# Rescheduling of the end-of-sequence norm and output projection, and of the normed FFN input's transpose and split, across TensorE, ScalarE and VectorE

A Trainium2 kernel in raw Bass, reviewed for correctness before it was run.

## The reference

~~~python
import numpy as np
import jax
import jax.numpy as jnp
def _softmax(x, axis=-1):
    return jax.nn.softmax(x, axis=axis)
def _gelu(x):
    return jax.nn.gelu(x, approximate=True)
def _silu(x):
    return jax.nn.silu(x)
def _sigmoid(x):
    return jax.nn.sigmoid(x)
def _layernorm(x, axis=-1, eps=1e-05):
    m = jnp.mean(x, axis=axis, keepdims=True)
    v = jnp.var(x, axis=axis, keepdims=True)
    return (x - m) / jnp.sqrt(v + eps)
def _scatter_add(tgt, idx, src, axis=0):
    return tgt.at[idx].add(src)
def _segment_sum(src, seg, n):
    return jax.ops.segment_sum(src, seg, n)
kernel_name = 'mk_seq_preln_d1_jaxref_r8_23dd58'
def setup_inputs(seed: int=0):
    np.random.seed(seed)
    _w = jnp.asarray
    def _L0_attn_setup():
        import jax, jax.numpy as jnp
        import numpy as np
        D_MODEL = 128
        D_INNER = 256
        N_HEADS = 8
        HEAD_DIM = D_INNER // N_HEADS
        D_STATE = 64
        CHUNK = 64
        D_CONV = 4
        EPS = float(np.finfo(np.float32).eps)
        PROJ_OUT = 2 * D_INNER + 2 * N_HEADS * D_STATE + N_HEADS
        def rmsnorm(x, w):
            return x * jax.lax.rsqrt(jnp.mean(x * x, axis=-1, keepdims=True) + EPS) * w
        def ssd_scan(x, dt, B_in, C_in, A_log):
            Bz, S, H, P = x.shape
            N = B_in.shape[-1]
            nc = S // CHUNK
            A = -jnp.exp(A_log)
            resh = lambda t: jnp.moveaxis(t.reshape((Bz, nc, CHUNK) + t.shape[2:]), 1, 0)
            xs = (resh(x), resh(dt), resh(B_in), resh(C_in))
            mask = jnp.tril(jnp.ones((CHUNK, CHUNK), bool))
            h0 = jnp.zeros((Bz, H, P, N), jnp.float32)
            def step(h, inp):
                x_c, dt_c, B_c, C_c = inp
                lcs = jnp.cumsum(dt_c * A, axis=1)
                lcsT = jnp.transpose(lcs, (0, 2, 1))
                diff = lcsT[:, :, :, None] - lcsT[:, :, None, :]
                M = jnp.exp(jnp.where(mask, diff, -jnp.inf))
                G = jnp.einsum('blhn,bihn->bhli', C_c, B_c)
                intra = jnp.einsum('bhli,bihp->blhp', M * G, x_c)
                inter = jnp.einsum('blh,blhn,bhpn->blhp', jnp.exp(lcs), C_c, h)
                total_decay = jnp.exp(lcsT[:, :, -1])
                h_new = total_decay[:, :, None, None] * h + jnp.einsum('bhl,blhp,blhn->bhpn', M[:, :, -1, :], x_c, B_c)
                return (h_new, intra + inter)
            _, ys = jax.lax.scan(step, h0, xs)
            return jnp.moveaxis(ys, 0, 1).reshape(Bz, S, H, P)
        key = jax.random.key(seed)
        ks = jax.random.split(key, 8)
        hidden = jax.random.normal(ks[0], (2, 512, D_MODEL), jnp.float32)
        w_in_proj = 0.02 * jax.random.normal(ks[1], (D_MODEL, PROJ_OUT), jnp.float32)
        conv_w = 0.2 * jax.random.normal(ks[2], (D_INNER, 1, D_CONV), jnp.float32)
        conv_b = jnp.zeros((D_INNER,), jnp.float32)
        w_dt = 0.02 * jax.random.normal(ks[3], (N_HEADS, D_INNER), jnp.float32)
        b_dt = 0.02 * jax.random.normal(ks[4], (D_INNER,), jnp.float32)
        A_log = jax.random.uniform(ks[5], (N_HEADS,), jnp.float32, np.log(0.001), np.log(0.1))
        D = jnp.ones((N_HEADS,), jnp.float32)
        w_out_proj = 0.02 * jax.random.normal(ks[6], (D_INNER, D_MODEL), jnp.float32)
        return {'hidden': hidden, 'w_norm_in': jnp.ones((D_MODEL,), jnp.float32), 'w_in_proj': w_in_proj, 'conv_w': conv_w, 'conv_b': conv_b, 'w_dt': w_dt, 'b_dt': b_dt, 'A_log': A_log, 'D': D, 'w_norm_out': jnp.ones((D_INNER,), jnp.float32), 'w_out_proj': w_out_proj}
    _L0_attn_in = _L0_attn_setup()
    def _L0_ffn_setup():
        import jax, jax.numpy as jnp
        import numpy as np
        B, S, D, F, O = (4, 256, 128, 512, 128)
        E, NS, K = (4, 2, 2)
        key = jax.random.key(seed)
        ks = jax.random.split(key, 6)
        def w(k, shape, fan_in):
            return jax.random.normal(k, shape, jnp.float32) * fan_in ** (-0.5)
        return {'x': jax.random.normal(ks[0], (B, S, D), jnp.float32), 'gate_w': w(ks[1], (D, E), D), 'gate_b': jnp.zeros((E,), jnp.float32), 'sw1': w(ks[2], (NS, D, F), D), 'sb1': jnp.zeros((NS, F), jnp.float32), 'sw2': w(ks[3], (NS, F, O), F), 'sb2': jnp.zeros((NS, O), jnp.float32), 'rw1': w(ks[4], (E, D, F), D), 'rb1': jnp.zeros((E, F), jnp.float32), 'rw2': w(ks[5], (E, F, O), F), 'rb2': jnp.zeros((E, O), jnp.float32)}
    _L0_ffn_in = _L0_ffn_setup()
    _d = {'L0_attn_hidden': _L0_attn_in['hidden'], 'L0_attn_w_norm_in': _L0_attn_in['w_norm_in'], 'L0_attn_w_in_proj': _L0_attn_in['w_in_proj'], 'L0_attn_conv_w': _L0_attn_in['conv_w'], 'L0_attn_conv_b': _L0_attn_in['conv_b'], 'L0_attn_w_dt': _L0_attn_in['w_dt'], 'L0_attn_b_dt': _L0_attn_in['b_dt'], 'L0_attn_A_log': _L0_attn_in['A_log'], 'L0_attn_D': _L0_attn_in['D'], 'L0_attn_w_norm_out': _L0_attn_in['w_norm_out'], 'L0_attn_w_out_proj': _L0_attn_in['w_out_proj'], 'L0_ffn_gate_w': _L0_ffn_in['gate_w'], 'L0_ffn_gate_b': _L0_ffn_in['gate_b'], 'L0_ffn_sw1': _L0_ffn_in['sw1'], 'L0_ffn_sb1': _L0_ffn_in['sb1'], 'L0_ffn_sw2': _L0_ffn_in['sw2'], 'L0_ffn_sb2': _L0_ffn_in['sb2'], 'L0_ffn_rw1': _L0_ffn_in['rw1'], 'L0_ffn_rb1': _L0_ffn_in['rb1'], 'L0_ffn_rw2': _L0_ffn_in['rw2'], 'L0_ffn_rb2': _L0_ffn_in['rb2']}
    _x0 = _d['L0_attn_hidden']
    _d['L0_attn_hidden'] = jax.random.normal(jax.random.fold_in(jax.random.key(seed), 1), (8, 512, 128), dtype=_x0.dtype)
    del _x0
    return _d
def reference(L0_attn_hidden, L0_attn_w_norm_in, L0_attn_w_in_proj, L0_attn_conv_w, L0_attn_conv_b, L0_attn_w_dt, L0_attn_b_dt, L0_attn_A_log, L0_attn_D, L0_attn_w_norm_out, L0_attn_w_out_proj, L0_ffn_gate_w, L0_ffn_gate_b, L0_ffn_sw1, L0_ffn_sb1, L0_ffn_sw2, L0_ffn_sb2, L0_ffn_rw1, L0_ffn_rb1, L0_ffn_rw2, L0_ffn_rb2):
    def _L0_attn_ref(hidden, w_norm_in, w_in_proj, conv_w, conv_b, w_dt, b_dt, A_log, D, w_norm_out, w_out_proj):
        import jax, jax.numpy as jnp
        import numpy as np
        D_MODEL = 128
        D_INNER = 256
        N_HEADS = 8
        HEAD_DIM = D_INNER // N_HEADS
        D_STATE = 64
        CHUNK = 64
        D_CONV = 4
        EPS = float(np.finfo(np.float32).eps)
        PROJ_OUT = 2 * D_INNER + 2 * N_HEADS * D_STATE + N_HEADS
        def rmsnorm(x, w):
            return x * jax.lax.rsqrt(jnp.mean(x * x, axis=-1, keepdims=True) + EPS) * w
        def ssd_scan(x, dt, B_in, C_in, A_log):
            Bz, S, H, P = x.shape
            N = B_in.shape[-1]
            nc = S // CHUNK
            A = -jnp.exp(A_log)
            resh = lambda t: jnp.moveaxis(t.reshape((Bz, nc, CHUNK) + t.shape[2:]), 1, 0)
            xs = (resh(x), resh(dt), resh(B_in), resh(C_in))
            mask = jnp.tril(jnp.ones((CHUNK, CHUNK), bool))
            h0 = jnp.zeros((Bz, H, P, N), jnp.float32)
            def step(h, inp):
                x_c, dt_c, B_c, C_c = inp
                lcs = jnp.cumsum(dt_c * A, axis=1)
                lcsT = jnp.transpose(lcs, (0, 2, 1))
                diff = lcsT[:, :, :, None] - lcsT[:, :, None, :]
                M = jnp.exp(jnp.where(mask, diff, -jnp.inf))
                G = jnp.einsum('blhn,bihn->bhli', C_c, B_c)
                intra = jnp.einsum('bhli,bihp->blhp', M * G, x_c)
                inter = jnp.einsum('blh,blhn,bhpn->blhp', jnp.exp(lcs), C_c, h)
                total_decay = jnp.exp(lcsT[:, :, -1])
                h_new = total_decay[:, :, None, None] * h + jnp.einsum('bhl,blhp,blhn->bhpn', M[:, :, -1, :], x_c, B_c)
                return (h_new, intra + inter)
            _, ys = jax.lax.scan(step, h0, xs)
            return jnp.moveaxis(ys, 0, 1).reshape(Bz, S, H, P)
        Bz, S, _ = hidden.shape
        residual = hidden
        h = rmsnorm(hidden, w_norm_in)
        proj = h @ w_in_proj
        o1, o2 = (D_INNER, 2 * D_INNER)
        o3 = o2 + N_HEADS * D_STATE
        o4 = o3 + N_HEADS * D_STATE
        z = proj[..., :o1]
        x = proj[..., o1:o2]
        B_flat = proj[..., o2:o3]
        C_flat = proj[..., o3:o4]
        dt_raw = proj[..., o4:]
        xt = jnp.transpose(x, (0, 2, 1))
        xc = jax.lax.conv_general_dilated(xt, conv_w, (1,), [(D_CONV - 1, 0)], dimension_numbers=('NCH', 'OIH', 'NCH'), feature_group_count=D_INNER) + conv_b[None, :, None]
        x = jax.nn.silu(jnp.transpose(xc, (0, 2, 1)))
        dt = jax.nn.softplus(dt_raw @ w_dt + b_dt)
        dt_h = dt.reshape(Bz, S, N_HEADS, HEAD_DIM).mean(-1)
        B_ssm = B_flat.reshape(Bz, S, N_HEADS, D_STATE)
        C_ssm = C_flat.reshape(Bz, S, N_HEADS, D_STATE)
        x_h = x.reshape(Bz, S, N_HEADS, HEAD_DIM)
        y = ssd_scan(x_h, dt_h, B_ssm, C_ssm, A_log)
        y = y + x_h * D[None, None, :, None]
        y = y.reshape(Bz, S, D_INNER)
        y = y * jax.nn.silu(z)
        y = rmsnorm(y, w_norm_out)
        return residual + y @ w_out_proj
    def _L0_ffn_ref(x, gate_w, gate_b, sw1, sb1, sw2, sb2, rw1, rb1, rw2, rb2):
        import jax, jax.numpy as jnp
        import numpy as np
        B, S, D, F, O = (4, 256, 128, 512, 128)
        E, NS, K = (4, 2, 2)
        weights = jax.nn.softmax(x @ gate_w + gate_b, axis=-1)
        topk_w, topk_i = jax.lax.top_k(weights, K)
        sh = jax.nn.relu(jnp.einsum('bsd,ndf->bsnf', x, sw1) + sb1)
        shared = (jnp.einsum('bsnf,nfo->bsno', sh, sw2) + sb2).sum(axis=2) / NS
        rh = jax.nn.relu(jnp.einsum('bsd,edf->bsef', x, rw1) + rb1)
        eo = jnp.einsum('bsef,efo->bseo', rh, rw2) + rb2
        gathered = jnp.take_along_axis(eo, topk_i[..., None], axis=2)
        routed = (gathered * topk_w[..., None]).sum(axis=2)
        return shared + routed
    x = L0_attn_hidden
    x = x + _L0_attn_ref(_layernorm(x, axis=-1), L0_attn_w_norm_in, L0_attn_w_in_proj, L0_attn_conv_w, L0_attn_conv_b, L0_attn_w_dt, L0_attn_b_dt, L0_attn_A_log, L0_attn_D, L0_attn_w_norm_out, L0_attn_w_out_proj)
    x = x + _L0_ffn_ref(_layernorm(x, axis=-1), L0_ffn_gate_w, L0_ffn_gate_b, L0_ffn_sw1, L0_ffn_sb1, L0_ffn_sw2, L0_ffn_sb2, L0_ffn_rw1, L0_ffn_rb1, L0_ffn_rw2, L0_ffn_rb2)
    return x
_drawn_inputs = setup_inputs
def setup_inputs(seed=0):
    import zlib
    import numpy as np
    out = dict(_drawn_inputs(seed))
    spreads = {'L0_attn_w_norm_in': (1.0, 0.2),
     'L0_attn_conv_b': (0.0, 0.1),
     'L0_attn_D': (1.0, 0.6),
     'L0_attn_w_norm_out': (1.0, 0.2),
     'L0_ffn_gate_b': (0.0, 0.1),
     'L0_ffn_sb1': (0.0, 0.332),
     'L0_ffn_sb2': (0.0, 0.1),
     'L0_ffn_rb1': (0.0, 0.4),
     'L0_ffn_rb2': (0.0, 0.271)}
    factors = {'L0_attn_w_dt': 200.0, 'L0_attn_b_dt': 200.0}
    for name, (base, spread) in spreads.items():
        noise = np.random.default_rng([zlib.crc32(name.encode()), seed]).standard_normal(out[name].shape)
        drawn = base * np.exp(spread * noise) if base else spread * noise
        out[name] = jnp.asarray(drawn.astype(out[name].dtype))
    for name, factor in factors.items():
        out[name] = (out[name] * factor).astype(out[name].dtype)
    return out
~~~

## The kernel before

This version passed the check below.

Parts that the change does not touch are left out, as marked.

~~~python
from contextlib import ExitStack
import numpy as np
import concourse.bass as bass
from concourse import mybir
ALU = mybir.AluOpType
ACT = mybir.ActivationFunctionType
AX_X = mybir.AxisListType.X
F32 = mybir.dt.float32
F32R = mybir.dt.float32r
BF16 = mybir.dt.bfloat16
P = 128
NCH = 4
SEQ = NCH * P
DI = 256
NB = DI // P
NH = 8
NP = NH // 2
HD = DI // NH
NS = 64
NG = 6
NE = 4
NF = 4
NBLK = NG * NF
TAPS = 4
RING = 3
LAG = 2
CHUNKS_FROM = 12
LATE = 4
LN_EPS = 1e-5
RMS_EPS = float(np.finfo(np.float32).eps)
CLAMP = 30.0
# ... lines 32 to 38 left out
def build(nc, a, out):
# ... lines 40 to 42 left out
    with ExitStack() as ctx:
        def sb(name, shape, dt=F32):
            return ctx.enter_context(nc.sbuf_tensor(name, shape, dt))
        def sem(name):
            return ctx.enter_context(nc.semaphore(name))
        bank = [ctx.enter_context(nc.psum_tensor(f"bank{i}", [P, 512], F32)) for i in range(8)]
        HID = bank[0:2]
        FOUT = bank[2]
        TR = bank[3]
        MAIN = bank[4:8]
        TR_BF = TR[:, 0:256].bitcast(BF16)
# ... lines 54 to 67 left out
        BT = sb("BT", [P, NP, SEQ])
        CT = sb("CT", [P, NP, SEQ])
# ... lines 70 to 277 left out
        def block_at(i, prev, older):
            q, b = (older, NBLK - LATE + i) if i < LATE else (prev, i - LATE)
            return None if q is None or i < 0 else (q, b)
        def at(k):
# ... lines 282 to 312 left out
        def _(pe):
# ... lines 314 to 432 left out
            def y_product(s, c):
# ... lines 434 to 455 left out
                ins.then_inc(y_psum, 1)
            def sum_squares(s, c):
                if c == 0 and is_seq(s, n_seq - 1):
                    pe.wait_ge(grow_ready, nth(s, 3, 3))
# ... lines 460 to 462 left out
                if c == NCH - 1:
                    ins.then_inc(ssq_psum, 1)
            def out_projection(s, c):
                if c == 0:
                    pe.wait_ge(mg_ready, nth(s, 8, 8))
# ... lines 468 to 523 left out
                mm(FOUT[:], w2h[:, g, k, :], act_h[:, r, :], start=False, stop=ends).then_inc(second_done, 1)
            def fold_gate():
                pe.wait_ge(tables_set, 5)
                pe.wait_ge(small_in, 3 * 16)
                pe.wait_ge(hTl_ready, 1)
                mm(TR[:, 0:NE], center[:], gw[:], start=True, stop=True).then_inc(gfold_psum, 1)
            def fold_weights(g):
                if g == 0:
                    pe.wait_ge(wf1_in, 2 * 16)
                if g > 1:
                    pe.wait_ge(w1l_set, g - 1)
                mm(HID[g % 2][:], center[:], wf_raw[:, 0, g, :], start=True, stop=False)
            def fold_bias(g):
                if g == 0:
                    pe.wait_ge(cols_set, 2)
                for k in range(NF):
                    b = g * NF + k
                    ins = mm(HID[g % 2][:, at(k)], b1_mean[:, b:b + 1].to_broadcast([P, P]), ident[:], start=False, stop=k == NF - 1)
                ins.then_inc(fold_psum, 1)
            def out_transposes(prev, older):
                if prev is not None:
                    pe.wait_ge(gate_logits, nth(prev, 2, 2))
                else:
                    pe.wait_ge(fTl_ready, nth(older, 1, 1))
                pe.wait_ge(acc_ready, nth(older, 4, 4))
                for c in range(NCH):
                    ins = nc.tensor.transpose(TR[:, at(c)], acc[:, at(c)], ident[:])
                ins.then_inc(outT_psum, 1)
            def scan_part(s, prev, older, i):
                if i == 2:
                    proj(s, 2)
                    proj(s, 3)
                if i == 3:
                    proj(s, 4)
                if i == 4:
                    proj(s, 5)
                    proj(s, 6)
                    proj(s, 7)
                if i in (5, 6):
                    proj(s, i + 3)
                    x_tokens(s, i - 5)
                if i == 7:
                    proj(s, 10)
                    proj(s, 11)
                if i in (8, 9):
                    proj(s, i + 4)
                if i == 9:
                    lcs(s, prev, older)
                if i == 10:
                    l_transposes(s)
                if i >= CHUNKS_FROM:
                    c, step = divmod(i - CHUNKS_FROM, 3)
                    if step == 0:
                        segments(s, c)
                        if c < NCH - 1:
                            b_tokens(s, c)
                    if step == 1:
                        gram(s, c, prev)
                        if c < NCH - 1:
                            growth_rows(s, c + 1)
                        elif not is_seq(s, n_seq - 1):
                            proj(s + 1, 0)
                    if step == 2:
                        y_product(s, c)
                        if c == NCH - 2 and not is_seq(s, n_seq - 1):
                            hn_transposes(s + 1)
            def body(s, prev, older):
                for i in range(NBLK):
                    if prev is not None:
                        if i == 5:
                            gate(prev)
                    if s is not None and i != CHUNKS_FROM:
                        scan_part(s, prev, older, i)
                    if prev is not None:
                        if i == 10:
                            g_transposes(s, prev)
                        if i in (11, 12):
                            weight_rows(s, prev, 2 * i - 22)
                            weight_rows(s, prev, 2 * i - 21)
                    if s is not None and i == CHUNKS_FROM:
                        scan_part(s, prev, older, i)
                    if older is not None and i == 7:
                        out_transposes(prev, older)
                    if new := block_at(i, prev, older):
                        first(*new)
                    if prev is not None and i == LATE - 1:
                        f_transposes(s, prev)
                    if old := block_at(i - LAG, prev, older):
                        second(*old)
                if prev is not None:
                    second(prev, NBLK - LATE - 2)
                    second(prev, NBLK - LATE - 1)
                if s is not None:
                    scan_end(s)
            def scan_end(s):
                for c in range(NCH - 1):
                    sum_squares(s, c)
                if not is_seq(s, n_seq - 1):
                    proj(s + 1, 1)
                for c in range(NCH):
                    out_projection(s, c)
                sum_squares(s, NCH - 1)
            def opening():
                pe.wait_ge(tables_set, 1)
                pe.wait_ge(wdt_col_set, 1)
                nc.tensor.transpose(MAIN[1][0:NH, 0:P], wdt_col[:], ident[:]).then_inc(wdtT_psum, 1)
                pe.wait_ge(wdtT_set, 1)
                pe.wait_ge(wdt_in, 16)
                mm(MAIN[2][:, 0:DI], wdtT[:], w_dt[:], start=True, stop=True).then_inc(wdt_psum, 1)
                hn_transposes(0)
                pe.wait_ge(rows_in, 6 * 16)
                nc.tensor.transpose(MAIN[0][:, 0:34], rows[:], ident[0:34, 0:34]).then_inc(cols_psum, 1)
                for j in (2, 3, 0, 1, 4, 5):
                    proj(0, j)
                fold_gate()
                proj(0, 6)
                proj(0, 7)
                fold_weights(0)
                fold_bias(0)
                proj(0, 8)
                proj(0, 9)
                x_tokens(0, 0)
                x_tokens(0, 1)
                lcs(0, None, None)
                proj(0, 10)
                proj(0, 11)
                proj(0, 12)
                l_transposes(0)
                proj(0, 13)
                for c in range(NCH):
                    segments(0, c)
                    if c < NCH - 1:
                        b_tokens(0, c)
                    gram(0, c, None)
                    fold_weights((1, 3, 4, 5)[c])
                    if c < NCH - 1:
                        growth_rows(0, c + 1)
                    else:
                        proj(1, 0)
                    fold_bias((1, 2, 4, 5)[c])
                    y_product(0, c)
                    if c == 0:
                        fold_weights(2)
                    if c == 1:
                        fold_bias(3)
                    if c == NCH - 2:
                        hn_transposes(1)
                scan_end(0)
            bodies(pe, opening, body)
        @block.scalar
        def _(act):
            def w2_high(n):
                if n == 0:
                    act.wait_ge(wf2_in, 2 * 16)
                nc.scalar.copy(w2h[:, n].rearrange("p b o -> p (b o)"), wf_raw[:, 1, n, :]).then_inc(w2h_set, 1)
            def w_high(to, col, n):
                nc.scalar.activation(wh[:, to:to + n], w_raw[:, col:col + n], ACT.Identity, scale=wn_in[:]).then_inc(wh_set, 1)
            def hT(s):
                act.wait_ge(hnT_psum, nth(s, 1, 1))
                nc.scalar.copy(hTh[:], TR[:]).then_inc(hTh_ready, 1)
            def x_copy(s, b):
                act.wait_ge(proj_psum, made(s, b))
                nc.scalar.copy(xpad[:, b, TAPS - 1:], MAIN[0 if b == 1 and is_seq(s, 0) else 1][:]).then_inc(xpad_ready, 1)
            def fT(prev):
                act.wait_ge(fT_psum, nth(prev, 1, 1))
                nc.scalar.activation(fTh[:], TR[:], ACT.Identity, bias=1.0).then_inc(fTh_ready, 1)
            def silu_z(s, b):
                act.wait_ge(proj_psum, made(s, b + 4))
                if (v := nth(s, 4, 0)) is not None:
                    act.wait_ge(yz_ready, v)
                nc.scalar.activation(szT[:, b, :], MAIN[b][:], ACT.Silu).then_inc(sz_ready, 1)
            def silu_x(s, b):
                act.wait_ge(conv_step, nth(s, 8, 4 * b + 4))
                if (v := nth(s, 1, 0)) is not None:
                    act.wait_ge(o_psum, v)
                nc.scalar.activation(yT[:, b, :], cv[:, b, :], ACT.Silu).then_inc(xT_ready, 1)
            def b_copy(s, b):
                act.wait_ge(proj_psum, made(s, b + 6))
                nc.scalar.copy(BT[:, b, :], MAIN[(b + 2) % 4][:]).then_inc(b_ready, 1)
            def c_copy(s, b):
                act.wait_ge(proj_psum, made(s, b + 10))
                nc.scalar.copy(CT[:, b, :], MAIN[b][:]).then_inc(c2_ready, 1)
            def xs_copy(s, i):
                act.wait_ge(xtok_psum, nth(s, 2, i + 1))
                nc.scalar.copy(xs[:, 2 * i:2 * i + 2, :].rearrange("p c d -> p (c d)"), MAIN[2 + i][:]).then_inc(xs_ready, 1)
            def softplus(s):
                act.wait_ge(dt_clamped, nth(s, 1, 1))
# ... lines 711 to 734 left out
                    act.wait_ge(out_ready, nth(older, 1, 1))
                act.wait_ge(x1_ready, nth(prev, 4, 4))
                nc.scalar.copy(x1_kept[:], x1).then_inc(x1_kept_ready, 1)
            def shared_out(prev):
                act.wait_ge(second_done, nth(prev, NBLK, 8))
                if (v := nth(prev, 1, 0)) is not None:
                    act.wait_ge(outT_psum, v)
                nc.scalar.activation(acc, FOUT[:], ACT.Identity, bias=b2sum[:], scale=0.5).then_inc(shared_ready, 1)
            def decays(s, c):
                if c == 0:
                    act.wait_ge(lneg_ready, nth(s, 1, 1))
                for hf in range(2):
                    act.wait_ge(seg_psum, nth(s, 8, 2 * c + hf + 1))
                    if hf == 0 and (v := nth(s, 8, 2 * c)) is not None:
                        act.wait_ge(mg_ready, v)
                    if c > 0 and hf == 0:
                        act.wait_ge(xw_ready, nth(s, 6, 2 * c))
                    for n in range(NP):
                        ins = nc.scalar.activation(decay[:, hf, n, :], MAIN[hf][:, at(n)], ACT.Exp, bias=lneg[:, c, 2 * n + hf:2 * n + hf + 1])
                    ins.then_inc(decay_ready, 1)
                if c < NCH - 1:
                    act.wait_ge(btok_psum, nth(s, 3, c + 1))
                    nc.scalar.copy(btok[:], TR[:]).then_inc(btok_ready, 1)
            def growth(s, c):
                act.wait_ge(grow_psum, nth(s, 3, c))
                if (v := nth(s, 3, c - 1)) is not None:
                    act.wait_ge(cte_ready, v)
                nc.scalar.activation(grow[:].rearrange("p n l -> p (n l)"), TR[:], ACT.Exp).then_inc(grow_ready, 1)
            def squares(s, c):
                act.wait_ge(yz_ready, nth(s, 4, c + 1))
                if c == 0 and (v := nth(s, 1, 0)) is not None:
                    act.wait_ge(ssq_psum, v)
                nc.scalar.activation(sq[:, :, at(c)], yT[:, :, at(c)], ACT.Square).then_inc(sq_ready, 1)
            def scan_part(s, i):
                if i == 2:
                    nc.scalar.preload_act_table_set("silu_and_others")
                if i in (3, 4):
                    silu_z(s, i - 3)
                    silu_x(s, i - 3)
                if i == 4:
                    b_copy(s, 0)
                    b_copy(s, 1)
                if i in (5, 6):
                    b_copy(s, i - 3)
                    xs_copy(s, i - 5)
                if i in (7, 8, 9):
                    c_copy(s, i - 6)
                if i == 9:
                    chunk_decays(s)
                if i >= CHUNKS_FROM:
                    c, step = divmod(i - CHUNKS_FROM, 3)
                    if step == 0:
                        decays(s, c)
                    if step == 1:
                        if c > 0:
                            squares(s, c - 1)
                        if c < NCH - 1:
                            growth(s, c + 1)
                        elif not is_seq(s, n_seq - 1):
                            x_copy(s + 1, 0)
                    if step == 2 and c == NCH - 2 and not is_seq(s, n_seq - 1):
                        hT(s + 1)
            def body(s, prev, older):
                for i in range(NBLK):
                    if prev is not None and i == LATE - 1:
                        fT(prev)
                    if prev is not None and i in (11, 12):
                        weight_copy(prev, 2 * i - 22)
                        weight_copy(prev, 2 * i - 21)
                    if s is not None:
                        scan_part(s, i)
                    if prev is not None and i == 9:
                        keep_x1(prev, older)
                    if new := block_at(i, prev, older):
                        relu(*new)
                    if s is not None and i == 4:
                        nc.scalar.preload_act_table_set("natural_log_exp_and_others")
                        softplus(s)
                    if prev is not None and i == 6:
                        gate_exps(prev)
                    if prev is not None and i == 7 + LATE + LAG:
                        shared_out(prev)
                if s is not None:
                    scan_end(s)
            def scan_end(s):
                if not is_seq(s, n_seq - 1):
                    x_copy(s + 1, 1)
                squares(s, NCH - 1)
            def opening():
                src = [a["sb1"].rearrange("n (b p) -> (n b) p", p=P), a["rb1"].rearrange("n (b p) -> (n b) p", p=P),
                       a["sb2"], a["rb2"], a["conv_b"].rearrange("(b p) -> b p", p=P), a["w_norm_out"].rearrange("(b p) -> b p", p=P)]
                act.dma_start(w_dt[:], a["w_dt"]).then_inc(wdt_in, 16)
                act.dma_start(b_dt[:], a["b_dt"].partition_broadcast(P)).then_inc(bdt_in, 16)
                r = 0
                for v in src:
                    act.dma_start(rows[r:r + v.shape[0], :], v).then_inc(rows_in, 16)
                    r += v.shape[0]
                act.dma_start(conv_w[:], a["conv_w"].rearrange("(b p) one k -> p b (one k)", p=P)).then_inc(conv_in, 16)
                act.dma_start(a_log[:], a["A_log"].partition_broadcast(P)).then_inc(alog_in, 16)
                nc.scalar.preload_act_table_set("natural_log_exp_and_others")
                act.wait_ge(wn_in_in, 16)
                act.wait_ge(win_in, 16)
                nc.scalar.activation(wdt_col[:], w_raw[:, 1536:1544], ACT.Identity, scale=wn_in[:]).then_inc(wdt_col_set, 1)
                w_high(X0, 256, DI)
                act.wait_ge(wdtT_psum, 1)
                nc.scalar.copy(wdtT[:], MAIN[1][0:NH, 0:P]).then_inc(wdtT_set, 1)
                w_high(Z0, 0, DI)
                act.wait_ge(wdt_psum, 1)
                nc.scalar.copy(wh[:, DT0:DT0 + DI], MAIN[2][:, 0:DI]).then_inc(wdth_set, 1)
                hT(0)
                w_high(B0, 512, 512)
                w_high(C0, 1024, 512)
                act.wait_ge(cols_psum, 1)
                nc.scalar.mul(cols[:, 0:24], MAIN[0][:, 0:24], 1.0 / P).then_inc(cols_set, 1)
                nc.scalar.copy(cols[:, 24:34], MAIN[0][:, 24:34]).then_inc(cols_set, 1)
                act.wait_ge(alog_in, 16)
                nc.scalar.activation(a_exp[:], a_log[:], ACT.Exp).then_inc(a_exp_set, 1)
                x_copy(0, 0)
                x_copy(0, 1)
                softplus(0)
                nc.scalar.preload_act_table_set("silu_and_others")
                silu_z(0, 0)
                silu_z(0, 1)
                b_copy(0, 0)
                b_copy(0, 1)
                silu_x(0, 0)
                silu_x(0, 1)
                nc.scalar.preload_act_table_set("natural_log_exp_and_others")
                b_copy(0, 2)
                b_copy(0, 3)
                chunk_decays(0)
                for b in (1, 2, 3):
                    c_copy(0, b)
                for i in range(CHUNKS_FROM, NBLK):
                    c, step = divmod(i - CHUNKS_FROM, 3)
                    scan_part(0, i)
                    if step == 1 and c < NCH - 1:
                        w2_high(2 * c)
                        w2_high(2 * c + 1)
                act.wait_ge(cols_set, 2)
                nc.scalar.activation(b2sh[:], b2s[:, 0:1], ACT.Identity, bias=b2s[:, 1:2]).then_inc(b2_set, 1)
                act.wait_ge(b2_set, 1)
                nc.scalar.mul(b2sum[:], b2sh[:], 0.5).then_inc(b2_set, 1)
                act.wait_ge(b2_set, 2)
                scan_end(0)
            bodies(act, opening, body)
        @block.vector
        def _(dve):
            v_ = nc.vector
            def w_low(to, col, n, done):
                dve.wait_ge(wh_set, done)
                v_.scalar_tensor_tensor(wl[:, to:to + n], w_raw[:, col:col + n], wn_in[:], f(wh[:, to:to + n]), ALU.mult, ALU.subtract)\
                    .then_inc(weights_set, 1)
            def gate_sums():
                dve.wait_ge(gfold_psum, 1)
                v_.scalar_tensor_tensor(gw_f[:], gb[:], 1.0 / P, TR[:, 0:NE], ALU.mult, ALU.add).then_inc(gfold_set, 1)
            def split_small():
                dve.wait_ge(gfold_set, 1)
                v_.tensor_copy(gwh[:], gw_f[:]).then_inc(gwh_set, 1)
                dve.wait_ge(gwh_set, 1)
                v_.tensor_tensor(gwl[:], gw_f[:], f(gwh[:]), ALU.subtract).then_inc(gwl_set, 1)
                for b in range(NB):
                    v_.tensor_scalar(w_out[:, b, :], w_out_raw[:, b, :], wn_out[:, b:b + 1], None, ALU.mult).then_inc(w_out_set, 1)
                dve.wait_ge(gwl_set, 1)
                dve.wait_ge(w_out_set, 2)
            def w1_parts(g):
                dve.wait_ge(fold_psum, g + 1)
                v_.tensor_copy(w1h[:, g, :], HID[g % 2][:]).then_inc(w1h_set, 1)
                dve.wait_ge(w1h_set, g + 1)
                v_.tensor_tensor(w1l[:, g, :], HID[g % 2][:], f(w1h[:, g, :]), ALU.subtract).then_inc(w1l_set, 1)
            def xs_copy(s, i):
                dve.wait_ge(xtok_psum, nth(s, 2, i + 1))
                v_.tensor_copy(xs[:, 2 * i:2 * i + 2, :].rearrange("p c d -> p (c d)"), MAIN[2 + i][:]).then_inc(xs_ready, 1)
# ... lines 908 to 1038 left out
            def norm2_apply(prev):
                dve.wait_ge(ln2_rs, nth(prev, 1, 1))
                for c in range(NCH):
                    v_.tensor_scalar(fn[:, c, :], x1[:, c, :], mv2[:, c, 0:1], rs2[:, c:c + 1], ALU.subtract, ALU.mult)\
                        .then_inc(fn_ready, 1)
            def fT_low(prev):
                dve.wait_ge(fTh_ready, nth(prev, 1, 1))
                v_.scalar_tensor_tensor(fTl[:], TR[:], 1.0, f(fTh[:]), ALU.add, ALU.subtract).then_inc(fTl_ready, 1)
            def logits(prev):
                dve.wait_ge(gate_psum, nth(prev, 1, 1))
                raw = TR[:, 0:NCH * NE].rearrange("p (c e) -> p c e", e=NE)
                v_.tensor_reduce(gmax[:], raw, AX_X, ALU.max).then_inc(gate_logits, 1)
                dve.wait_ge(gate_logits, nth(prev, 2, 1))
                v_.tensor_tensor(lg[:], raw, gmax[:].unsqueeze(2).to_broadcast([P, NCH, NE]), ALU.subtract).then_inc(gate_logits, 1)
            def top_two(prev):
                def step(k):
                    dve.wait_ge(gate_steps, nth(prev, 13, k))
                dve.wait_ge(gate_exp, nth(prev, 1, 1))
                v_.tensor_reduce(gsum[:], gexp[:], AX_X, ALU.add).then_inc(gate_steps, 1)
                step(1)
                v_.reciprocal(gsum[:], gsum[:]).then_inc(gate_steps, 1)
                step(2)
                v_.tensor_tensor(gw_n[:], gexp[:], gsum[:].unsqueeze(2).to_broadcast([P, NCH, NE]), ALU.mult).then_inc(gate_steps, 1)
                step(3)
                mine = gw_n[:].unsqueeze(3).to_broadcast([P, NCH, NE, NE])
                other = gw_n[:].unsqueeze(2).to_broadcast([P, NCH, NE, NE])
                v_.tensor_tensor(above[:], mine, other, ALU.is_lt).then_inc(gate_steps, 1)
                v_.tensor_tensor(level[:], mine, other, ALU.is_le).then_inc(gate_steps, 1)
                step(5)
                v_.tensor_tensor(level[:].rearrange("p c e j -> p c (e j)"), level[:].rearrange("p c e j -> p c (e j)"),
                                 lower[:].rearrange("p e j -> p (e j)").unsqueeze(1).to_broadcast([P, NCH, NE * NE]),
                                 ALU.mult).then_inc(gate_steps, 1)
                step(6)
                v_.tensor_tensor(above[:], above[:], level[:], ALU.max).then_inc(gate_steps, 1)
                step(7)
                v_.tensor_reduce(rank[:], above[:].rearrange("p c e j -> p (c e) j"), AX_X, ALU.add).then_inc(gate_steps, 1)
                step(8)
                v_.scalar_tensor_tensor(kept[:].rearrange("p c e -> p (c e)"), rank[:], 1.5, gw_n[:].rearrange("p c e -> p (c e)"),
                                        ALU.is_lt, ALU.mult).then_inc(gate_kept, 1)
                dve.wait_ge(gate_kept, nth(prev, 1, 1))
                three_parts(kept[:], gparts, grem1, grem2, gate_steps, prev, 13, 8)
            def gT_copy(prev):
                dve.wait_ge(gT_psum, nth(prev, 1, 1))
                v_.tensor_copy(gT[:], B2_BF[0:3 * NE, :]).then_inc(gT_ready, 1)
            def act_low(prev, b):
                r = b % RING
                dve.wait_ge(act_h_ready, nth(prev, NBLK, b + 1))
                v_.scalar_tensor_tensor(act_l[:, r, :], HID[b % 2][:], 0.0, f(act_h[:, r, :]), ALU.max, ALU.subtract)\
                    .then_inc(act_l_ready, 1)
            def routed_out(prev, e):
                dve.wait_ge(second_done, nth(prev, NBLK, 12 + 4 * e))
                dve.wait_ge(wbc_ready, nth(prev, 4, 4))
                if (v := nth(prev, 4, e)) is not None:
                    dve.wait_ge(acc_ready, v)
                v_.scalar_tensor_tensor(term, FOUT[:], b2r[:, e:e + 1], wbc[:, e, :], ALU.add, ALU.mult).then_inc(term_ready, 1)
            def store(prev):
                dve.wait_ge(x1_kept_ready, nth(prev, 1, 1))
                dve.wait_ge(outT_psum, nth(prev, 1, 1))
                if (v := nth(prev, 16, 0)) is not None:
                    dve.wait_ge(out_stored, v)
                v_.tensor_tensor(out_t.rearrange("p c d -> p (c d)"), TR[:], x1_kept[:].rearrange("p c d -> p (c d)"), ALU.add)\
                    .then_inc(out_ready, 1)
            def scan_part(s, i):
                last = is_seq(s, n_seq - 1)
                if i == 7:
                    c_copy(s, 0)
                if i == 6:
                    dt_decay(s)
                if i == 9:
                    l_parts(s)
                if i == 10:
                    lT_copy(s)
                if i == 11:
                    residual(s)
                if i >= CHUNKS_FROM:
                    attend(s, *divmod(i - CHUNKS_FROM, 3))
                if i == 15 and not last:
                    norm1(s + 1)
                if i == 18 and not last:
                    norm1_apply(s + 1)
            def body(s, prev, older):
                for i in range(NBLK):
                    if prev is not None:
                        if i == 1:
                            norm2_apply(prev)
                        if i == 4:
                            fT_low(prev)
                    if s is not None:
                        scan_part(s, i)
                    if prev is not None:
                        if i == 0:
                            add_residual(prev)
                            norm2(prev)
                        if i == 5:
                            logits(prev)
                        if i == 7:
                            top_two(prev)
                        if i == 10:
                            gT_copy(prev)
                    if older is not None and i == 7:
                        store(older)
                    if new := block_at(i, prev, older):
                        act_low(*new)
                    if s is not None:
                        if i in (0, 1):
                            conv(s, 1, (2 * i, 2 * i + 1))
                        if i == 2:
                            dt_add(s, 0)
                            dt_add(s, 1)
                            dt_clamp(s)
                        if not is_seq(s, n_seq - 1):
                            if i == NBLK - 4:
                                hT_low(s + 1)
                            if i == NBLK - 2:
                                conv(s + 1, 0, (0, 1))
                            if i == NBLK - 1:
                                conv(s + 1, 0, (2, 3))
                    if older is not None and i == 3 + LAG:
                        routed_out(older, 3)
                    if prev is not None and i in (15 + LAG, 19 + LAG):
                        routed_out(prev, (i - 15 - LAG) // 4)
                if prev is not None:
                    routed_out(prev, 2)
                if s is not None:
                    mean_square(s)
            def opening():
                norm1(0)
                dve.wait_ge(wn_in_in, 16)
                norm1_apply(0)
                w_low(X0, 256, DI, 1)
                dve.wait_ge(wdth_set, 1)
                v_.tensor_tensor(wl[:, DT0:DT0 + DI], MAIN[2][:, 0:DI], f(wh[:, DT0:DT0 + DI]), ALU.subtract).then_inc(weights_set, 1)
                w_low(Z0, 0, DI, 2)
                hT_low(0)
                w_low(B0, 512, 512, 3)
                w_low(C0, 1024, 512, 4)
                dve.wait_ge(bdt_in, 16)
                dt_add(0, 0)
                dt_add(0, 1)
                dt_clamp(0)
                dve.wait_ge(a_exp_set, 1)
                v_.tensor_scalar(a_neg[:], a_exp[:], -1.0 / HD, None, ALU.mult).then_inc(a_neg_set, 1)
                dve.wait_ge(conv_in, 16)
                dve.wait_ge(cols_set, 2)
                conv(0, 0, range(TAPS))
                conv(0, 1, range(TAPS))
                dve.wait_ge(a_neg_set, 1)
                dt_decay(0)
                xs_copy(0, 0)
                xs_copy(0, 1)
                gate_sums()
                l_parts(0)
                c_copy(0, 0)
                lT_copy(0)
                residual(0)
                split_small()
                dve.wait_ge(d_in, 8 * 16)
                for i in range(CHUNKS_FROM, NBLK):
                    c, step = divmod(i - CHUNKS_FROM, 3)
                    if step == 0:
                        for n in ((0,), (1,), (2, 3), (4,))[c]:
                            w1_parts(n)
                    scan_part(0, i)
                    if i == NBLK - 4:
                        hT_low(1)
                    if i == NBLK - 2:
                        conv(1, 0, (0, 1))
                    if i == NBLK - 1:
                        w1_parts(NG - 1)
                        conv(1, 0, (2, 3))
                mean_square(0)
            bodies(dve, opening, body)
        @block.gpsimd
        def _(pool):
            g = nc.gpsimd
            def w2_low(n):
                pool.wait_ge(w2h_set, n + 1)
                g.tensor_tensor(w2l[:, n].rearrange("p b o -> p (b o)"), wf_raw[:, 1, n, :],
                                f(w2h[:, n].rearrange("p b o -> p (b o)")), ALU.subtract).then_inc(w2l_set, 1)
            def rsqrt1(s):
                pool.wait_ge(ln1_v, nth(s, 2, 2))
                g.tensor_tensor(rs1[:].rearrange("p a c -> p (a c)"), v1[:].rearrange("p a c -> p (a c)"), half[:], ALU.pow)\
                    .then_inc(ln1_rs, 1)
            def opening():
                for t, v in ((ident, 0.0), (half, -0.5), (state, 0.0)):
                    g.memset(t[:], v).then_inc(zeros_set, 1)
                g.memset(xpad[:, :, 0:TAPS - 1], 0.0).then_inc(zeros_set, 1)
                pool.wait_ge(zeros_set, 4)
                g.affine_select(out=ident[:], in_=ident[:], pattern=[[-1, P]], compare_op=ALU.not_equal, fill=1.0, base=0,
# ... lines 1228 to 1318 left out
_INS = ["hidden", "w_norm_in", "w_in_proj", "conv_w", "conv_b", "w_dt", "b_dt", "A_log", "D", "w_norm_out", "w_out_proj"]
_FFN = ["gate_w", "gate_b", "sw1", "sb1", "sw2", "sb2", "rw1", "rb1", "rw2", "rb2"]
def kernel(**inputs):
# ... lines 1322 to 1326 left out
    for name in ["L0_attn_" + n for n in _INS] + ["L0_ffn_" + n for n in _FFN]:
        v = np.ascontiguousarray(inputs[name])
        arrays[name + "_dram"] = v
        args[name.split("_", 2)[2]] = nc.dram_tensor(name + "_dram", v.shape, _mybir.dt.from_np(v.dtype), kind="ExternalInput").ap()
    out = nc.dram_tensor("out_dram", inputs["L0_attn_hidden"].shape, _mybir.dt.float32, kind="ExternalOutput").ap()
# ... lines 1332 to 1335 left out
~~~

## The change

The change shortens two waits at a sequence boundary. In `scan_end`, all four `sum_squares` now run first, then the output projections, then the next sequence's second x projection. ScalarE takes the last `squares` before `x_copy(s + 1, 1)`, so the mean square is available sooner. The transposes of the normed FFN input move one block slot earlier on TensorE, and VectorE forms the low half `fTl` in slot 2 instead of slot 4, so the gate and the first expert blocks find their operands ready.

~~~diff
--- before.py
+++ after.py
@@ -605,9 +605,9 @@
                     if older is not None and i == 7:
                         out_transposes(prev, older)
                     if new := block_at(i, prev, older):
                         first(*new)
-                    if prev is not None and i == LATE - 1:
+                    if prev is not None and i == LATE - 2:
                         f_transposes(s, prev)
                     if old := block_at(i - LAG, prev, older):
                         second(*old)
                 if prev is not None:
@@ -615,15 +615,14 @@
                     second(prev, NBLK - LATE - 1)
                 if s is not None:
                     scan_end(s)
             def scan_end(s):
-                for c in range(NCH - 1):
+                for c in range(NCH):
                     sum_squares(s, c)
+                for c in range(NCH):
+                    out_projection(s, c)
                 if not is_seq(s, n_seq - 1):
                     proj(s + 1, 1)
-                for c in range(NCH):
-                    out_projection(s, c)
-                sum_squares(s, NCH - 1)
             def opening():
                 pe.wait_ge(tables_set, 1)
                 pe.wait_ge(wdt_col_set, 1)
                 nc.tensor.transpose(MAIN[1][0:NH, 0:P], wdt_col[:], ident[:]).then_inc(wdtT_psum, 1)
@@ -816,11 +815,11 @@
                         shared_out(prev)
                 if s is not None:
                     scan_end(s)
             def scan_end(s):
+                squares(s, NCH - 1)
                 if not is_seq(s, n_seq - 1):
                     x_copy(s + 1, 1)
-                squares(s, NCH - 1)
             def opening():
                 src = [a["sb1"].rearrange("n (b p) -> (n b) p", p=P), a["rb1"].rearrange("n (b p) -> (n b) p", p=P),
                        a["sb2"], a["rb2"], a["conv_b"].rearrange("(b p) -> b p", p=P), a["w_norm_out"].rearrange("(b p) -> b p", p=P)]
                 act.dma_start(w_dt[:], a["w_dt"]).then_inc(wdt_in, 16)
@@ -1120,10 +1119,8 @@
                 for i in range(NBLK):
                     if prev is not None:
                         if i == 1:
                             norm2_apply(prev)
-                        if i == 4:
-                            fT_low(prev)
                     if s is not None:
                         scan_part(s, i)
                     if prev is not None:
                         if i == 0:
@@ -1138,8 +1135,10 @@
                     if older is not None and i == 7:
                         store(older)
                     if new := block_at(i, prev, older):
                         act_low(*new)
+                    if prev is not None and i == LATE - 2:
+                        fT_low(prev)
                     if s is not None:
                         if i in (0, 1):
                             conv(s, 1, (2 * i, 2 * i + 1))
                         if i == 2:
~~~

## The check

The check is the build for the chip, then a run in the instruction-level simulator with its race detector on. The run must end, and the outputs must be finite and agree with the reference within bounds. The ways it can end:

A. it passes
B. a data race: two accesses to the same memory (SBUF, PSUM or DRAM) that nothing orders, a PSUM bank conflict among them
C. a semaphore race: a wait that different increments can meet, or an increment or clear that is not ordered with a wait and can change what the wait sees
D. deadlock or hang: instructions wait on each other for ever, whether the build finds the cycle, the simulator stops, or the run times out
E. NaN or inf turns up in an output or on the way
F. wrong values: finite, but they differ from the reference by more than the check allows
G. a read of memory that was never written or still holds another tile's data, or an access out of bounds
H. the build refuses the kernel: no space, an operand or instruction that the hardware rules do not allow, or a check of the builder such as low-precision accumulation
I. the chip stops the program with an error

## The review, before the run

**`scan_end`, progress.** TensorE's `sum_squares(s, 3)` needs the fourth `squares`. ScalarE now issues that first in its `scan_end`, behind `act.wait_ge(yz_ready, nth(s, 4, c + 1))`. That wait is fed by the last `y_product`, which TensorE issued in slot 23. `x_copy(s + 1, 1)` then waits for `proj(s + 1, 1)`, which now comes after `out_projection` on TensorE. No cycle appears.

**`scan_end`, counts.** The order of increments within `proj_psum`, `sq_ready`, `xpad_ready` and `ssq_psum` is unchanged, so `made(...)` and `nth(...)` still match.

**`scan_end`, banks.** The `grow_ready` wait in `sum_squares` suggests its sums sit in `TR`. `proj(s + 1, 1)` uses `MAIN[1]`. The old order let `x_copy` read `MAIN[1]` while `out_projection` ran, so the projection's bank must be another one. `ssq_psum` now fires before `o_psum`. A hidden reader that used `ssq_psum` as proof of the projection would break, but a separate `o_psum` exists and `silu_x` waits on it.

**`xpad` reuse.** `x_copy(s + 1, 1)` overwrites what `conv(s, 1)` read. ScalarE already passed `conv_step` 8 in `silu_x(s, 1)`. Safe.

**`TR` for the earlier transposes.** The sources come from `norm2_apply` in slot 1. On VectorE this follows `mean_square` and `add_residual`, so the sums have been read. `gate(prev)` in slot 5 still follows. Safe as far as shown.

**VectorE progress.** `fT_low` in slot 2 waits for `fTh_ready`, given by ScalarE at the start of slot 3. That needs `fT_psum` from TensorE's slot 2 and `relu` of slot 2. Neither depends on later VectorE work. No deadlock.

**`fTh` and `fTl`, the least trusted place.** Both are single buffers, written whole with no sequence index: `nc.scalar.activation(fTh[:], TR[:], ...)` and `v_.scalar_tensor_tensor(fTl[:], TR[:], ...)`. Their readers include the `first` matmuls of the current FFN sequence.

With `LATE = 4` and `NBLK = 24`, `block_at` returns `(older, NBLK - LATE + i)` for i = 0..3. Blocks 20, 21, 22 and 23 of `older` therefore run in slots 0 to 3 of the body that prepares `prev`. `first(older, 23)` in slot 3 still needs the old sequence's `fTh` and `fTl`.

Before, `f_transposes` stood right after `first` in slot `LATE - 1` = 3. TensorE completes matmuls in program order (the Trainium skill, "TensorE: Matmul & The Clock Gate"). So `fT_psum` also proved that block 23 had finished reading.

That was the only protection of `fTh`. `fT` waits solely on `act.wait_ge(fT_psum, nth(prev, 1, 1))`, and `fT_low` solely on `fTh_ready`.

After, TensorE runs `first(older, 22)`, `f_transposes(s, prev)`, `second(older, 20)`, `proj(s, 4)`, `first(older, 23)`. `fT_psum` fires before block 23 is issued. ScalarE's `fT(prev)` opens slot 3, ahead of `relu(older, 23)`, so nothing on ScalarE delays it. VectorE's `fT_low` sits in slot 2, ahead of `act_low(older, 23)`.

In the other direction, `first(older, 23)` should wait only for `HID[1]`, released by `act_low` of block 21 in slot 1. No visible wait orders it after `fT`. The write of `fTh`, and then of `fTl`, is unordered with TensorE's read.

One 512-column ScalarE pass takes roughly 0.6 µs. `second` and `proj` put several 512-column matmuls between the transposes and block 23. The overwrite can therefore land before or during the read. Block 23 of `older`, the last quarter of expert 3's hidden layer, would be computed from the next sequence's activations. The first body with `older` set is `body(2, 1, 0)`, and eight sequences run, so the path is reached.

**Shapes, dtypes, uninitialised reads.** Nothing in these changed.

Chances: A 4%, B 87%, C 1%, D 3%, E 0.5%, F 3.5%, G 0.5%, H 0.3%, I 0.2%.

Forecast: B

## The result

The version failed with a data race.

~~~text
RaceCondition: Single-core race (core 0)
READ(fTh) without proper synchronization with prior op WRITE(fTh) which is Activation instruction #187, but this READ is only synchronized with Activation instructions through #185.
Prior Instruction I-3455 : ACT Activation wait:S[fT_psum]>=2 out=[dt.float32r@fTh_set:[[512, 128], [1, 512]]] in=[dt.float32@bank3_set:[[512, 128], [1, 512]], 1, 1, 0] func=ActivationFunctionType.Identity  update:S[fTh_ready]++1
Current Instruction I-1061 :  PE Matmult out=[dt.float32@bank1_set:[[512, 128], [1, 512]]] in=[dt.float32r@fTh_set:[[512, 128], [1, 512]], dt.float32r@w1l_set+2944:[[3072, 128], [1, 128]]] start_tensor_calc=False stop_tensor_calc=False tile_size=(128, 128) tile_position=(0, 0) 
~~~

## The repair

A later version passed the same check. Against the failing version:

~~~diff
--- before.py
+++ after.py
@@ -600,19 +600,19 @@
                         if i in (11, 12):
                             weight_rows(s, prev, 2 * i - 22)
                             weight_rows(s, prev, 2 * i - 21)
                     if s is not None and i == CHUNKS_FROM:
                         scan_part(s, prev, older, i)
                     if older is not None and i == 7:
                         out_transposes(prev, older)
                     if new := block_at(i, prev, older):
                         first(*new)
-                    if prev is not None and i == LATE - 2:
+                    if prev is not None and i == LATE - 1:
                         f_transposes(s, prev)
                     if old := block_at(i - LAG, prev, older):
                         second(*old)
                 if prev is not None:
                     second(prev, NBLK - LATE - 2)
                     second(prev, NBLK - LATE - 1)
                 if s is not None:
                     scan_end(s)
             def scan_end(s):
@@ -1114,36 +1114,36 @@
                 if i == 15 and not last:
                     norm1(s + 1)
                 if i == 18 and not last:
                     norm1_apply(s + 1)
             def body(s, prev, older):
                 for i in range(NBLK):
                     if prev is not None:
                         if i == 1:
                             norm2_apply(prev)
+                        if i == LATE - 1:
+                            fT_low(prev)
                     if s is not None:
                         scan_part(s, i)
                     if prev is not None:
                         if i == 0:
                             add_residual(prev)
                             norm2(prev)
                         if i == 5:
                             logits(prev)
                         if i == 7:
                             top_two(prev)
                         if i == 10:
                             gT_copy(prev)
                     if older is not None and i == 7:
                         store(older)
                     if new := block_at(i, prev, older):
                         act_low(*new)
-                    if prev is not None and i == LATE - 2:
-                        fT_low(prev)
                     if s is not None:
                         if i in (0, 1):
                             conv(s, 1, (2 * i, 2 * i + 1))
                         if i == 2:
                             dt_add(s, 0)
                             dt_add(s, 1)
                             dt_clamp(s)
                         if not is_seq(s, n_seq - 1):
                             if i == NBLK - 4:
~~~

## Which parts matter

Each of these was run through the same check:

- only the part of the repair at lines 609 to 609 (from `if prev is not None and i == LATE - 2:`) of the failing version: passed the check
- only the part of the repair at lines 1123 to 1123 (from `if s is not None:`) of the failing version: failed with a data race ("RaceCondition: Single-core race (core 0) / READ(fTl) without proper synchronization with prior op WRITE(fTl) which is DVE instruction #144, but this READ is only synchronized with DVE instructions through #142. / Prior Instruction I-4597 : DVE TensorScalarPtr wait:S[fTh_ready]>=1 out=[dt.float32r@fTl_set:[[512, 128], [1, 512]]] in=[dt.float32@bank3_set:[[512, 128], [1, 512]], 1, dt.float32@fTh_set:[[512, 128], [1, 512]]] op0=AluOpType.add reverse0=False op1=AluOpType.subtract reverse1=False apply_transpose=False is_tensor_scalar_addr=False is_scalar_tens")
- only the part of the repair at lines 1139 to 1140 (from `if prev is not None and i == LATE - 2:`) of the failing version: deadlocked ("DeadlockException: Deadlock detected! / simulate(): machine quiescent with 59 timeline(s) still parked — deadlock: /   core 0 I-3273: parked on SemWait { wait: SyncWait { sync_type: semaphore, id: 207, ant_name: Some("hid_psum"), wait_mode: sem_ge_imm, wait_value: Some(1), wait_reg: None }, receive_overhead_ns: 8 }")

## Why

**The fault.** `fTh` and `fTl` are single buffers with no sequence index. Each is rewritten whole once per sequence by `fT(prev)` on ScalarE and `fT_low(prev)` on VectorE. The `first` matmuls read them, and those of the last four blocks run late. With `LATE = 4` and `NBLK = 24`, `block_at` returns `(older, NBLK - LATE + i)` for i = 0..3. Blocks 20 to 23 of the older sequence therefore run in slots 0 to 3 of the body that prepares `prev`.

**What ordered them before.** `fT` shows one wait: `act.wait_ge(fT_psum, nth(prev, 1, 1))`. Before the change, `f_transposes(s, prev)` came in slot `LATE - 1` = 3, right after `first(older, 23)`. TensorE completes matmuls in program order, so the increment of `fT_psum` also meant that block 23 had read `fTh`. No other wait shown ahead of `fT` says so.

**After the change.** `if prev is not None and i == LATE - 2:` moves the transposes to slot 2. TensorE's order becomes `first(older, 22)`, `f_transposes`, `second(older, 20)`, `proj(s, 4)`, `first(older, 23)`. `fT_psum` can rise before block 23 is issued, and ScalarE's `fT(prev)` opens slot 3. Nothing shown orders that write with the read.

**The message.** The prior instruction writes all 512 columns of `fTh` from `bank3`, which is `TR`, after `fT_psum>=2`. The matmul reads `fTh` against `w1l_set+2944` into `bank1`, which is `HID[1]`. A row of `w1l` has 3072 = 24·128 elements, and 2944 = 23·128, so this is block 23. If `fT_psum` counts one per sequence, the value 2 means `prev` = 1 and `older` = 0, the first body with an older sequence. The checker took the write before the read, with TensorE synchronized only through Activation #185 while the write is #187. Block 23 of the older sequence could thus read the next sequence's input.

**The repair.** Putting `f_transposes` back in slot 3 (line 609) removes the fault. Alone, with `fT_low` still in slot 2, it passed. It is a cure: TensorE's program order and the `fT_psum` wait again put the read before the write. `fTl` is covered too, because `fT_low` waits on `fTh_ready`.

**The other parts.** The two `fT_low` parts form one move, and the pass without them shows it is not needed. Their separate failures come from splitting the move.

- With line 1123 alone, `fT_low` is called in slots 2 and 3, so `fTl` is written twice per body. The reported `fTl` write waits `S[fTh_ready]>=1`. The likely cause is that the second write comes after the first increment of `fTl_ready` has released the reader.
- With lines 1139 to 1140 alone, `fT_low` is never called and `fTl_ready` never rises. The waiter, parked on `hid_psum` at 1, is probably ScalarE's `relu` in slot 4. The holder would be TensorE's `first(prev, 0)`, also in slot 4, which `relu` needs. It would be stopped waiting for `fTl`. Both bodies are left out, so this step is inferred.

The `scan_end` changes on TensorE and ScalarE stay in the version that passed. They do not cause the race by themselves.

**Not settled.** The run stopped at `fTh`. Whether `fTl` would also have been reported in the failing version, and whether the output would have been wrong there, is not run.

## On a chip

It could do harm: the Trainium skill, "Trainium Architecture — The Big Picture", says that engines run in parallel and synchronize only through semaphores, and that unsynchronized access to the same memory is a real hazard. By the code, block 23 of the older sequence could then be computed from the next sequence's `fTh`, giving wrong numbers. How often depends on timing, and nothing shown measures it.

## The review in hindsight

The review named the fault and the right letter. The deciding step was to expand `block_at` with numbers and find that block 23 of `older` still runs in slot 3. It then asked what `fT_psum` had proved besides the transposes: "So `fT_psum` also proved that block 23 had finished reading." Writing out TensorE's order after the move showed that this proof was gone. The message confirms it: offset 2944 is block 23, and the one wait printed with the write is on `fT_psum`.

One point holds for the failing version, and the runs show its limit. The review lists "VectorE's `fT_low` sits in slot 2, ahead of `act_low(older, 23)`" among the things that leave the writes unordered. The run with only line 609 restored passed with `fT_low` still there, so its place does no harm once the transposes follow block 23. That `fTl` races as well in the failing version follows from the code but was not reported by that run.

## What to carry to other kernels

When an instruction that raises a semaphore is moved earlier in its engine's order, list everything its increment used to prove, including that earlier reads on that engine had finished. In a pipelined schedule, find the last reader of each single buffer by counting the blocks that spill into the next body, and check that the next writer's wait still covers that reader. Here the producer's move broke the order. The consumer's earlier place passed once the producer was back, but such a move needs its own check: in slot 4 `fT_low` had also stood behind `act_low(older, 23)`.
